# A change to a kernel

A Trainium2 kernel in raw Bass. Each change is traced through the code before it is run; then its result is given, and at the end why.

## The inputs

The reference program's inputs, by name, type and shape:

~~~text
L0_attn_x: float32 [8, 512, 128]
L0_attn_W_qkv: float32 [128, 384]
L0_attn_b_qkv: float32 [384]
L0_attn_W_out: float32 [128, 128]
L0_attn_b_out: float32 [128]
L0_ffn_gate_w: float32 [64, 128]
L0_ffn_gate_b: float32 [64]
L0_ffn_w1: float32 [64, 88, 128]
L0_ffn_w2: float32 [64, 128, 88]
L0_ffn_w3: float32 [64, 88, 128]
L0_ffn_ws1: float32 [176, 128]
L0_ffn_ws2: float32 [128, 176]
L0_ffn_ws3: float32 [176, 128]
~~~

## The kernel

This version passes the check below. Parts that the changes do not touch are left out, as marked.

~~~python
from contextlib import ExitStack
import concourse.bass as bass
from concourse import mybir
ALU = mybir.AluOpType
ACT = mybir.ActivationFunctionType
AX = mybir.AxisListType.X
F32 = mybir.dt.float32
BF16 = mybir.dt.bfloat16
I32 = mybir.dt.int32
P = 128
TOPK = 6
CAP = 64
LN_EPS = 1e-5
FEAT_EPS = 1e-4
DEN_EPS = 1e-6
HEADS = 16
CHUNK = 32
NONE = -32768.0
def macaron_kernel(nc, x, w_qkv, b_qkv, w_out, b_out, gate_wT, gate_b, w1T, w2T, w3T, ws1T, ws2T, ws3T, out):
    B, L, D = x.shape
    T = B * L
    NI = T // P
    NE = gate_wT.shape[1]
    I = w1T.shape[2]
    NS = NE * CAP // P
    E = D // HEADS
    VW = HEADS * (E + 1)
    HV = VW // 2
    NQ = L // P
    NC = P // CHUNK
    RW = 2 * NI + 1
    PER = 7
    NB = -(-NS // PER)
    LEAD = (16, 6)
    NQT = 4
    NG = 4
    GI = NI // NG
    NSH = NI // 4
    EARLY = 4
    BASE_AFTER = EARLY - 2
    QS = float(E) ** -0.5
    NH = 2 * NQ
    STATES = (0, 2, 1)
    AFTER = ((), (0, 1, 2), (3, 4), (5, 6, 7))
    ctx = ExitStack()
    with ctx:
        def sb(name, shape, dt=F32):
            return ctx.enter_context(nc.sbuf_tensor(name, shape, dt))
        def sem(name):
            return ctx.enter_context(nc.semaphore(name))
        rows_d = nc.dram_tensor("rows_d", (T, D), F32, kind="Internal").ap()
        planes_d = [nc.dram_tensor(f"planes{f}_d", (4 * T, D), F32, kind="Internal").ap() for f in range(2)]
        attn_d = nc.dram_tensor("attn_d", (T, D), F32, kind="Internal").ap()
        X = sb("X", [P, NI, D])
        A = sb("A", [P, NI, D])
        XT = sb("XT", [P, T])
        Bb = sb("Bb", [P, NE * RW])
        Cb = sb("Cb", [P, 2 * NI * (NE + 2)])
        Eb = sb("Eb", [P, NE * NI])
        w1s = sb("w1s", [P, NE, I])
# ... lines 61 to 64 left out
        before = sb("before", [P, P])
        causal = sb("causal", [P, CHUNK])
        own = sb("own", [P, VW])
        chm = sb("chm", [P, NC])
        upto = sb("upto", [P, NC])
        hm = sb("hm", [P, 4])
# ... lines 71 to 93 left out
        PL = sb("PL", [P, NI * D])
# ... lines 95 to 99 left out
        R = Bb[:, :].rearrange("p (e r) -> p e r", e=NE)
        Y = Bb[:, 0:NS * D].rearrange("p (s d) -> p s d", s=NS)
        BI = Cb[:, 0:NI * (NE + 2)].rearrange("p (i e) -> p i e", i=NI)
        RP = Cb[:, NI * (NE + 2):2 * NI * (NE + 2)].rearrange("p (i e) -> p i e", i=NI)
        OH = Cb[:, 0:NE * CAP].rearrange("p (e c) -> p e c", e=NE)
        HE = NE // NQT
        GL = [[A_flat[:, 2048 + 512 * (2 * j + k):2560 + 512 * (2 * j + k)].bitcast(BF16)
               .rearrange("p (c e) -> p c e", c=CAP) for k in range(2)] for j in range(2)]
        EX = Eb[:, :].rearrange("p (i e) -> p i e", i=NI)
        M = Eb[:, :].rearrange("p (e i) -> p e i", e=NE)
        CUM = A_flat[:, 0:NE * NI].rearrange("p (e i) -> p e i", e=NE)
        LE = Eb[:, 0:NS * NI].rearrange("p (s i) -> p s i", s=NS)
        XBT = [ring[:, k * P:(k + 1) * P] for k in range(2)]
        o = 2 * P
        SG = [ring[:, o + k * I:o + (k + 1) * I] for k in range(2)]
        o += 2 * I
        GA = [ring[:, o + k * I:o + (k + 1) * I] for k in range(2)]
        o += 2 * I
        GT = [ring[0:I, o + k * P:o + (k + 1) * P] for k in range(2)]
        SHARED_BUFS = []
        for buf in (PL, w3s[:, :, :].rearrange("p e i -> p (e i)")):
            parts = [buf[0:I, 512 * k:512 * k + 512] for k in range(8)]
            SHARED_BUFS.append((parts[0:2], parts[2:4], (parts[4:6], parts[6:8])))
        PR = A_flat[:, 0:4 * L]
        Q4 = A_flat[:, 4 * L:8 * L].rearrange("p (j t) -> p j t", j=4)
        VX = Bb[:, 0:NQ * NC * VW].rearrange("p (q h c f) -> p q h c f", q=NQ, h=HEADS, c=NC)
        o = NQ * NC * VW
        HTB, KT, QT0 = (Bb[:, o + k * L:o + (k + 1) * L] for k in range(3))
        SW = Cb[:, 0:NQ * NC * VW].rearrange("p (q c v) -> p q c v", q=NQ, c=NC)
        VN0 = Cb[:, o:o + NQ * VW]
        o += NQ * VW
        EQ, RQ, AT, OO = (Eb[:, k * L:(k + 1) * L] for k in range(4))
        spare = w3s[:, :, :].rearrange("p e i -> p (e i)")
        QT1, EK, RK = (spare[:, k * L:(k + 1) * L] for k in range(3))
        QT = (QT0, QT1)
        VN = [v.rearrange("p (q h f) -> p q h f", q=NQ, h=HEADS) for v in (VN0, spare[:, 3 * L:3 * L + NQ * VW])]
        KN = spare[:, 4 * L + NQ * VW:4 * L + NQ * VW + NC * L].rearrange("p (c q k) -> p c q k", c=NC, q=NQ)
        AN = ring[:, 0:L].rearrange("p (c k) -> p c k", c=NC)
        bank = [ctx.enter_context(nc.psum_tensor(f"bank{k}", [P, 512], F32)) for k in range(8)]
# ... lines 139 to 187 left out
        PRIMED = 1
# ... lines 189 to 200 left out
        vx_ready = sem("vx_ready")
        kn_ps = sem("kn_ps")
        kn_sb = sem("kn_sb")
        sc_ps = sem("sc_ps")
        sc_sb = sem("sc_sb")
        kv_ps = sem("kv_ps")
        kv_sb = sem("kv_sb")
        sb_ready = sem("sb_ready")
        o_ps = sem("o_ps")
        o_step = sem("o_step")
        an_ready = sem("an_ready")
        anT_ps = sem("anT_ps")
        anT_sb = sem("anT_sb")
        pr_ps = sem("pr_ps")
        oo_ready = sem("oo_ready")
        attn_out = sem("attn_out")
        oo_stored = sem("oo_stored")
        attn_in = [sem(f"attn_in{g}") for g in range(NG)]
        x_blk = x.rearrange("b l d -> (b l) d").rearrange("(p i) d -> p i d", p=P)
        out_blk = out.rearrange("b l d -> (b l) d").rearrange("(p i) d -> p i d", p=P)
        rows_blk = rows_d.rearrange("(p i) d -> p i d", p=P)
        PLANES = (A_flat, PL[:, :], Cb[:, 0:T], Bb[:, 0:T])
        N_SMALL = 12
        SHARED = ((0, 1), (4, 5))
        block = ctx.enter_context(nc.Block())
        @block.sync
        def _(sp):
            for g in range(NG):
                sp.dma_start(X[:, GI * g:GI * g + GI, :], x_blk[:, GI * g:GI * g + GI, :]).then_inc(part_in[g], 16)
            sp.dma_start(gate_s[:, :], gate_wT).then_inc(small_in, 16)
            sp.dma_start(gateb[:, :], gate_b.rearrange("(a e) -> a e", a=1).broadcast_to([P, NE])).then_inc(small_in, 16)
            sp.dma_start(ws1s[:, :], ws1T).then_inc(small_in, 16)
            sp.dma_start(ws3s[:, :], ws3T).then_inc(small_in, 16)
# ... lines 234 to 238 left out
            sp.dma_start(bq[:, 2:3], b_qkv[0:D].rearrange("(p a) -> p a", a=1)).then_inc(small_in, 16)
            sp.dma_start(bv[:, :], b_qkv[2 * D:3 * D].rearrange("(a e) -> a e", a=1).broadcast_to([P, D])).then_inc(small_in, 16)
            sp.dma_start(bo[:, :], b_out.rearrange("(a e) -> a e", a=1).broadcast_to([P, D])).then_inc(small_in, 16)
            def clear_planes(f):
                for k in range(4):
                    dst = planes_d[f][k * T:(k + 1) * T, :].rearrange("(p a i) d -> p a (i d)", p=P, i=4)
                    sp.dma_start(dst, zeros[:, :].unsqueeze(1).broadcast_to([P, NI // 4, 4 * D])).then_inc(planes_zero, 16)
            for dst, src in ((w1s, w1T), (w3s, w3T), (w2s, w2T)):
                sp.dma_start(dst[:, :, :], src).then_inc(w_in, 16)
            for f in range(2):
# ... lines 249 to 262 left out
                if f == 0:
                    clear_planes(1)
                    sp.sem_inc(oo_stored, PRIMED)
                    for b in range(B):
                        sp.wait_ge(oo_ready, PRIMED + b + 1)
                        for q in range(NQ):
                            sp.dma_start(attn_d[b * L + q * P:b * L + (q + 1) * P, :].rearrange("(c t) d -> t c d", t=CHUNK),
                                         OO[32 * q:32 * q + 32, :].rearrange("p (c d) -> p c d", c=NC)).then_inc(attn_out, 16)
                        sp.wait_ge(attn_out, 16 * NQ * (b + 1))
                        sp.sem_inc(oo_stored, 1)
                        rows = slice(P // B * b, P // B * (b + 1))
# ... lines 274 to 285 left out
        def _(pool):
            made = [0]
            def then(ins):
                made[0] += 1
                ins.then_inc(const_step, 1)
                pool.wait_ge(const_step, made[0])
            def keep(t, op, base, pattern, per_partition, fill):
                then(pool.affine_select(out=t, in_=t, compare_op=op, fill=fill, base=base, pattern=pattern,
                                        channel_multiplier=per_partition))
            def count(t, base, pattern, per_partition):
                then(pool.iota(t, pattern=pattern, base=base, channel_multiplier=per_partition,
                               allow_small_or_imprecise_dtypes=True))
# ... lines 298 to 327 left out
            for f in range(2):
                pool.wait_ge(small_in, 16 * N_SMALL)
                for g in range(NG):
                    pool.wait_ge(recip_ready, NG * f + g + 1)
                    tiles = slice(GI * g, GI * g + GI)
                    pool.tensor_tensor(out=R[:, :, NI:2 * NI].rearrange("p e i -> p i e")[:, tiles, :], in0=EX[:, tiles, :],
                                       in1=st[:, 7, tiles].unsqueeze(2).broadcast_to([P, GI, NE]),
                                       op=ALU.mult).then_inc(scores_ready, 1)
                    pool.wait_ge(scores_ready, NG * f + g + 1)
                    pool.tensor_tensor(out=BI[:, tiles, 0:NE], in0=R[:, :, NI:2 * NI].rearrange("p e i -> p i e")[:, tiles, :],
                                       in1=gateb[:, :].unsqueeze(1).broadcast_to([P, GI, NE]), op=ALU.add)\
                        .then_inc(biased, 1)
                def counts():
                    for h in range(NQT):
                        ex = slice(HE * h, HE * h + HE)
                        pool.wait_ge(base_ready, f + 1)
                        pool.tensor_tensor(out=R[:, ex, 0:NI], in0=CUM[:, ex, :],
                                           in1=st2[:, 4, ex].unsqueeze(2).broadcast_to([P, HE, NI]),
                                           op=ALU.add).then_inc(counts_ready, 1)
                def shared_gates(g):
                    SH, H3, HS = SHARED_BUFS[g >= EARLY]
                    for k in range(2):
                        n = (f * NSH + g) * 2 + k
                        pool.wait_ge(sh_copied, 2 * n + 2)
                        if g >= 2:
                            pool.wait_ge(z_ps, f * NSH + g - 1)
                        pool.tensor_tensor(out=HS[g % 2][k], in0=SH[k], in1=H3[k], op=ALU.mult).then_inc(sh_gated, 1)
                for g in range(EARLY):
                    shared_gates(g)
# ... lines 357 to 359 left out
                pool.wait_ge(rows_out, 16 * NG * (f + 1))
                def add(s):
                    if s == 0:
                        pool.wait_ge(planes_zero, 16 * 4 * (f + 1))
                    pool.wait_ge(y_sb, f * NS + s + 1)
                    n = f * (NS // 2) + s // 2
                    if n:
                        pool.wait_ge(added[s % 2], 16 * n)
                    pool.indirect_dma_start(out=planes_d[f], in_=Y[:, s, :], in_offset=None,
                                            out_offset=bass.IndirectOffsetOnAxis(ap=put_i[:, s:s + 1], axis=0),
                                            bounds_check=4 * T - 1, oob_is_err=False,
                                            compute_op=ALU.add).then_inc(added[s % 2], 16)
                fetched = 0
                for s in range(NS):
                    ahead = min(NS, s + 1 + max(LEAD[1], LEAD[0] - s // 2))
                    for t in range(fetched, ahead):
# ... lines 376 to 379 left out
                        pool.indirect_dma_start(out=A[:, t, :], out_offset=None, in_=rows_d,
                                                in_offset=bass.IndirectOffsetOnAxis(ap=tok_i[:, t:t + 1], axis=0),
                                                bounds_check=T - 1, oob_is_err=False).then_inc(gathered[t % 8], 16)
                    fetched = ahead
                    add(s)
                def add_planes(g):
                    cols = slice(g * GI * D, (g + 1) * GI * D)
                    pool.wait_ge(part_in[g], 16 + 64 * (f + 1))
                    pool.tensor_tensor(out=PLANES[2][:, cols], in0=PLANES[2][:, cols], in1=PLANES[3][:, cols],
                                       op=ALU.add).then_inc(planes_added, 1)
                for g in range(EARLY, NSH):
                    if g >= NSH - 2:
# ... lines 392 to 395 left out
                if f == 0:
                    pool.wait_ge(group_ready, NG)
                    pool.sem_inc(vx_ready, PRIMED)
                    def block_diagonal(b, par):
                        pool.wait_ge(v_ready, b + 1)
                        pool.wait_ge(o_ps, PRIMED + b)
                        for c in range(NC):
                            pool.tensor_tensor(out=VX[:, :, :, c, :].rearrange("p q h f -> p (q h) f"),
                                               in0=VN[par].rearrange("p q h f -> p (q h) f"),
                                               in1=chm[:, c:c + 1].unsqueeze(2).broadcast_to([P, NQ * HEADS, E + 1]),
                                               op=ALU.mult).then_inc(vx_ready, 1)
                    with pool.Fori(0, B // 2) as i:
                        block_diagonal(2 * i, 0)
                        block_diagonal(2 * i + 1, 1)
        @block.scalar
        def _(act):
            act.wait_ge(ident_ready, 1)
            def norm(n, token_order, exponentials=None):
                def copies(j):
                    for g in (2 * j, 2 * j + 1):
                        act.wait_ge(xT_ps, n * NSH + g + 1)
                        if token_order:
                            dst = XT[:, :].rearrange("d (p i) -> d i p", i=NI)[:, 4 * g:4 * g + 4, :]
                            src = bank[g % 2][:, :].rearrange("d (i p) -> d i p", i=4)
                        else:
                            dst, src = XT[:, 512 * g:512 * g + 512], bank[g % 2][:, :]
                        act.activation(dst, src, ACT.Copy).then_inc(xT_sb, 1)
                def normalise(j):
                    act.wait_ge(scale_ready, NG * n + j + 1)
                    for i in range(GI * j, GI * j + GI):
                        ins = act.activation(A[:, i, :], X[:, i, :], ACT.Identity, bias=st[:, 1, i:i + 1],
                                             scale=st[:, 4, i:i + 1])
                    ins.then_inc(normed[j], 1)
# ... lines 429 to 442 left out
            def ffn(f):
                def exponentials(g):
                    act.wait_ge(shifted, NG * f + g + 1)
                    for i in range(GI * g, GI * g + GI):
                        ins = act.activation(EX[:, i, :], bank[2 + g][:, (i % GI) * NE:(i % GI + 1) * NE], ACT.Exp,
                                             bias=st[:, 5, i:i + 1], accum_out=st[:, 6, i:i + 1])
                    ins.then_inc(exp_done, 1)
                norm(2 * f, False, exponentials)
                for g in range(2, NG):
                    exponentials(g)
                def shared_copies(g):
                    SH, H3, HS = SHARED_BUFS[g >= EARLY]
                    for k in range(2):
                        n = (f * NSH + g) * 2 + k
                        b1, b3 = SHARED[k]
                        act.wait_ge(sh_ps, n + 1)
                        if n >= 2:
                            act.wait_ge(sh_gated, n - 1)
                        act.activation(SH[k], bank[b1][0:I, :], ACT.Silu).then_inc(sh_copied, 1)
                        act.activation(H3[k], bank[b3][0:I, :], ACT.Copy).then_inc(sh_copied, 1)
                def shared_add(g):
                    act.wait_ge(z_ps, f * NSH + g + 1)
                    act.activation(X[:, 4 * g:4 * g + 4, :].rearrange("p i d -> p (i d)"), bank[7][:, :], ACT.Copy,
                                   scale=0.5).then_inc(z_added, 1)
                def shared(first, last):
                    for g in range(first, last + 1):
                        if g < last:
                            shared_copies(g)
                        if g > first:
                            shared_add(g - 1)
                shared(0, EARLY)
                def copy_xbT(s):
                    act.wait_ge(xbT_ps, f * NS + s + 1)
                    if s >= 2:
                        act.wait_ge(h_ps, f * NS + s - 1)
                    act.activation(XBT[s % 2], bank[(0, 5)[s % 2]][:, 0:P], ACT.Copy).then_inc(xbT_sb, 1)
                def silu(s):
                    act.wait_ge(h_ps, f * NS + s + 1)
                    if s >= 2:
                        act.wait_ge(gated, f * NS + s - 1)
                    act.activation(SG[s % 2], bank[2 + s % 2][:, 0:I], ACT.Silu)\
                        .then_inc(silu_done, 1)
                def copy_gT(s):
                    act.wait_ge(gT_ps, f * NS + s + 1)
                    if s >= 2:
                        act.wait_ge(y_ps, f * NS + s - 1)
                    act.activation(GT[s % 2], bank[(1, 6)[s % 2]][0:I, 0:P], ACT.Copy).then_inc(gT_sb, 1)
                for s in range(NS + 3):
                    if s < NS:
                        copy_xbT(s)
                    if 1 <= s <= NS:
                        silu(s - 1)
                    if 2 <= s <= NS + 1:
                        copy_gT(s - 2)
                shared(EARLY, NSH)
# ... lines 498 to 504 left out
            def slice_h(b):
                act.wait_ge(v_ps, PRIMED + b)
                act.activation(HTB, XT[:, bass.ds(b * L, L)], ACT.Copy).then_inc(hTb_sb, 1)
            def features(b):
                act.wait_ge(qT_ps, b + 1)
                act.wait_ge(q_ready, PRIMED + b)
                act.activation(EQ, bank[0][:, :], ACT.Exp, bias=bq[:, 2:3], scale=QS).then_inc(q_read, 1)
                act.activation(RQ, bank[0][:, :], ACT.Relu, bias=bq[:, 2:3], scale=QS).then_inc(q_read, 1)
                act.wait_ge(kT_ps, b + 1)
                act.wait_ge(k_ready, PRIMED + b)
                act.activation(EK, bank[1][:, :], ACT.Exp, bias=bq[:, 1:2]).then_inc(k_read, 1)
                act.activation(RK, bank[1][:, :], ACT.Relu, bias=bq[:, 1:2]).then_inc(k_read, 1)
            def split_q(b, par):
                act.wait_ge(q_ready, PRIMED + b + 1)
                act.wait_ge(sc_ps, PRIMED + 4 * b)
                for j in range(4):
                    act.activation(Q4[:, j, :], QT[par], ACT.Copy, scale=hm[:, j:j + 1]).then_inc(q4_ready, 1)
            def copy_kn(b):
                act.wait_ge(kn_ps, b + 1)
                act.wait_ge(kv_ps, PRIMED + NH * b)
                for c in range(NC):
                    act.activation(KN[:, c, :, :].rearrange("p q k -> p (q k)"), bank[3][:, :], ACT.Copy,
                                   scale=upto[:, c:c + 1]).then_inc(kn_sb, 1)
            def copy_anT(b):
                act.wait_ge(anT_ps, PRIMED + b + 1)
                act.wait_ge(pr_ps, PRIMED + b)
                act.activation(AT, bank[3][:, :], ACT.Copy).then_inc(anT_sb, 1)
            def step(b, par, first=False, last=False):
                if not last:
                    features(b + 1)
                    if not (isinstance(b, int) and b + 2 >= B):
                        slice_h(b + 2)
                if not first:
                    copy_anT(b - 1)
                if not last:
                    split_q(b + 1, 1 - par)
                    copy_kn(b + 1)
# ... lines 542 to 556 left out
        def _(pe):
            pe.wait_ge(ident_ready, 1)
            def xT(n, g):
                pe.wait_ge(normed[g // 2], n + 1)
                if g >= 2:
                    pe.wait_ge(xT_sb, n * NSH + g - 1)
                for i in range(4 * g, 4 * g + 4):
                    ins = pe.transpose(bank[g % 2][:, (i % 4) * P:(i % 4 + 1) * P], A[:, i, :], ident[:, :])
                ins.then_inc(xT_ps, 1)
            def ffn(f):
                def logits(g):
                    pe.wait_ge(xT_sb, 2 * f * NSH + 2 * g + 2)
                    for i in range(8 * g, 8 * g + 8):
                        ins = pe.matmul(bank[2 + g][:, (i % 8) * NE:(i % 8 + 1) * NE], XT[:, i * P:(i + 1) * P],
                                        gate_s[:, :], start=True, stop=True)
                    ins.then_inc(logits_ps, 1)
# ... lines 573 to 581 left out
                def shared_hidden(g, k):
                    n = (f * NSH + g) * 2 + k
                    if g == 0 and k == 1:
                        pe.wait_ge(exp_done, NG * (f + 1))
                    if g == EARLY:
                        pe.wait_ge(y_sb, (f + 1) * NS)
                    if g:
                        pe.wait_ge(sh_copied, 2 * (n - 1))
                    for w, bk in zip((ws1s, ws3s), SHARED[k]):
                        ins = pe.matmul(bank[bk][0:I, :], w[:, k * I:(k + 1) * I], XT[:, 512 * g:512 * g + 512],
                                        start=True, stop=True)
                    ins.then_inc(sh_ps, 1)
                def shared_out(g):
                    n = f * NSH + g
                    if n:
                        pe.wait_ge(z_added, n)
                    pe.matmul(bank[7][:, :], twice[:, :], X[:, 4 * g:4 * g + 4, :].rearrange("p i d -> p (i d)"),
                              start=True, stop=False, skip_group_check=True)
                    pe.wait_ge(sh_gated, 2 * n + 2)
                    for i in range(4):
                        for k in range(2):
                            ins = pe.matmul(bank[7][:, i * D:(i + 1) * D], SHARED_BUFS[g >= EARLY][2][g % 2][k][:, i * P:(i + 1) * P], ws2s[:, k, :],
                                            start=False, stop=(k == 1), skip_group_check=True)
                    ins.then_inc(z_ps, 1)
                def base():
                    pe.wait_ge(totals, f + 1)
                    pe.matmul(bank[6][:, 0:NE], before[:, :], st2[:, 1, :], start=True, stop=True).then_inc(base_ps, 1)
                def look_up():
                    for s in range(NS):
# ... lines 611 to 636 left out
                def looked_up(bk):
                    pe.wait_ge(slots_ready, NB * f + bk - 1)
                def xb_turn(s):
                    if s == 1:
                        looked_up(5)
                    pe.wait_ge(gathered[s % 8], 16 * (f * (NS // 8) + s // 8 + 1))
                    if s >= 2:
                        pe.wait_ge(xbT_sb, f * NS + s - 1)
                    pe.transpose(bank[(0, 5)[s % 2]][:, 0:P], A[:, s, :], ident[:, :]).then_inc(xbT_ps, 1)
                def hidden(s):
                    pe.wait_ge(xbT_sb, f * NS + s + 1)
                    if s < 2:
                        looked_up(2 + s)
                    if s >= 2:
                        pe.wait_ge(gated, f * NS + s - 1)
                    for w, off in ((w1s, 0), (w3s, I)):
                        for k in range(2):
                            ins = pe.matmul(bank[2 + s % 2][CAP * k:CAP * k + CAP, off:off + I], XBT[s % 2][:, CAP * k:CAP * k + CAP],
                                            w[:, 2 * s + k, :], start=True, stop=True)
                    ins.then_inc(h_ps, 1)
                def g_turn(s):
                    pe.wait_ge(gated, f * NS + s + 1)
                    if s == 1:
                        looked_up(6)
                    if s >= 2:
                        pe.wait_ge(gT_sb, f * NS + s - 1)
                    pe.transpose(bank[(1, 6)[s % 2]][0:I, 0:P], GA[s % 2], ident[:, :]).then_inc(gT_ps, 1)
                def expert_out(s):
                    pe.wait_ge(gT_sb, f * NS + s + 1)
                    if s >= 2:
                        pe.wait_ge(y_sb, f * NS + s - 1)
                    for k in range(2):
                        ins = pe.matmul(bank[(4, 7)[s % 2]][CAP * k:CAP * k + CAP, 0:D], GT[s % 2][:, CAP * k:CAP * k + CAP],
                                        w2s[:, 2 * s + k, :], start=True, stop=True)
                    ins.then_inc(y_ps, 1)
# ... lines 672 to 686 left out
            ffn(0)
            for g in range(NSH):
                xT(1, g)
            pe.wait_ge(xT_sb, 2 * NSH)
            for s in (v_ps, sc_ps, kv_ps, pr_ps, o_ps, anT_ps):
                pe.sem_inc(s, PRIMED)
            def project(b):
                pe.wait_ge(hTb_sb, b + 1)
                if not (isinstance(b, int) and b == 0):
                    pe.wait_ge(kv_sb, PRIMED + NH * (b - 1))
                    pe.wait_ge(q_read, 2 * b)
                    pe.wait_ge(v_ready, b)
                    pe.wait_ge(k_read, 2 * b)
                pe.matmul(bank[0][:, :], wqkv[:, 0:D], HTB, start=True, stop=True).then_inc(qT_ps, 1)
                pe.matmul(bank[1][:, :], wqkv[:, D:2 * D], HTB, start=True, stop=True).then_inc(kT_ps, 1)
                for q in range(NQ):
                    ins = pe.matmul(bank[2][:, q * D:(q + 1) * D], HTB[:, q * P:(q + 1) * P], wqkv[:, 2 * D:3 * D],
                                    start=True, stop=True)
                ins.then_inc(v_ps, 1)
            def turn_k(b):
                if not (isinstance(b, int) and b == 0):
                    pe.wait_ge(oo_ready, PRIMED + b - 1)
                pe.wait_ge(k_ready, PRIMED + b + 1)
                for q in range(NQ):
                    ins = pe.transpose(bank[3][:, q * P:(q + 1) * P], KT[:, q * P:(q + 1) * P], ident[:, :])
                ins.then_inc(kn_ps, 1)
            def turn_out(b):
                if not (isinstance(b, int) and b == B - 1):
                    pe.wait_ge(kn_sb, PRIMED + NC * (b + 2))
                pe.wait_ge(an_ready, 2 * (b + 1))
                for c in range(NC):
                    ins = pe.transpose(bank[3][:, c * P:(c + 1) * P], AN[:, c, :], ident[:, :])
                ins.then_inc(anT_ps, 1)
            def project_out(b):
                pe.wait_ge(anT_sb, b + 1)
                for c in range(NC):
                    ins = pe.matmul(bank[3][:, c * D:(c + 1) * D], AT[:, c * P:(c + 1) * P], wout[:, :],
                                    start=True, stop=True)
                ins.then_inc(pr_ps, 1)
            def step(b, par, first=False, last=False):
                if not last:
                    project(b + 1)
                pe.wait_ge(q4_ready, 4 * b + 4)
                pe.wait_ge(k_ready, PRIMED + b + 1)
                if not first:
                    turn_out(b - 1)
                for g in range(4):
                    rows = slice(32 * g, 32 * g + 32)
                    for q in range(NQ):
                        for c in range(NC):
                            t0 = q * P + c * CHUNK
                            ins = pe.matmul(bank[4 + g][CHUNK * c:CHUNK * c + CHUNK, q * P:(q + 1) * P]
                                            .rearrange("p (j t) -> p j t", j=4),
                                            KT[rows, t0:t0 + CHUNK], Q4[rows, :, t0:t0 + CHUNK],
                                            start=True, stop=True)
                    ins.then_inc(sc_ps, 1)
                    if g == 1:
                        pe.wait_ge(kn_sb, PRIMED + NC * (b + 1))
                        if last:
                            pe.wait_ge(v_ready, b + 1)
                        else:
                            pe.wait_ge(v_ready, b + 2)
                            pe.wait_ge(q_read, 2 * (b + 2))
                            pe.wait_ge(k_read, 2 * (b + 2))
                    for m in AFTER[g]:
                        q = m // 2
                        if m >= len(STATES):
                            pe.wait_ge(kv_sb, PRIMED + NH * b + m + 1 - len(STATES))
                        for k in range(1 if m == NH - 1 else 2):
                            ins = pe.matmul(bank[STATES[m % len(STATES)]][:, k * VW:(k + 1) * VW], KN[:, 2 * (m % 2) + k, q, :],
                                            VN[par][:, q, :, :].rearrange("p h f -> p (h f)"), start=True, stop=True)
                        ins.then_inc(kv_ps, 1)
                if not first:
                    project_out(b - 1)
                pe.wait_ge(vx_ready, PRIMED + NC * (b + 1))
                pe.wait_ge(sc_sb, 4 * b + 4)
                for h in range(HEADS):
                    ob = bank[4 + h // 8][:, 0:NC * HV].rearrange("p (c h f) -> p c h f", c=NC, h=8)
                    for q in range(NQ):
                        o = (h // 4) * L + q * P + (h % 4) * CHUNK
                        pe.matmul(ob[32 * q:32 * q + 32, :, h % 8, :], PR[:, o:o + CHUNK],
                                  VX[:, q, h, :, :], start=(h % 8 == 0), stop=False, skip_group_check=True)
                pe.wait_ge(kv_sb, PRIMED + NH * (b + 1))
                pe.wait_ge(sb_ready, (NQ - 1) * (b + 1))
                for half in range(2):
                    for c in range(NC):
                        for q in range(NQ):
                            if q + c == 0:
                                continue
                            t0 = q * P + c * CHUNK
                            before_c = SW[:, q, c - 1, :] if c else SW[:, q - 1, NC - 1, :]
                            ins = pe.matmul(bank[4 + half][32 * q:32 * q + 32, c * HV:(c + 1) * HV], QT[par][:, t0:t0 + CHUNK],
                                            before_c[:, half * HV:(half + 1) * HV], start=False, stop=True, skip_group_check=True)
                ins.then_inc(o_ps, 1)
                if not last:
                    turn_k(b + 1)
            project(0)
            turn_k(0)
            step(0, 0, first=True)
            with pe.Fori(0, (B - 2) // 2) as i:
                step(2 * i + 1, 1)
                step(2 * i + 2, 0)
            step(B - 1, 1, last=True)
            turn_out(B - 1)
            project_out(B - 1)
            ffn(1)
        @block.vector
        def _(dve):
            steps = [0]
            def then(ins):
                steps[0] += 1
                ins.then_inc(dve_step, 1)
                dve.wait_ge(dve_step, steps[0])
            def over(v, n):
                return v.unsqueeze(2).broadcast_to([P, v.shape[1], n])
            dve.memset(zeros[:, :], 0.0).then_inc(zero_set, 1)
            dve.memset(top8[:, :, :], 0.0)
# ... lines 804 to 821 left out
                def stats(g):
                    for i in range(GI * g, GI * g + GI):
                        ins = dve.bn_stats(bn[:, i, :], X[:, i, :])
                    then(ins)
                    for i in range(GI * g, GI * g + GI):
                        ins = dve.bn_aggr(mv[:, i, :], bn[:, i, :])
                    ins.then_inc(stats_ready, 1)
                def scales(g):
                    dve.wait_ge(std_ready, NG * n + g + 1)
                    cols = slice(GI * g, GI * g + GI)
                    then(dve.reciprocal(st[:, 4, cols], st[:, 3, cols]))
                    dve.scalar_tensor_tensor(st[:, 1, cols], mv[:, cols, 0], -1.0, st[:, 4, cols], ALU.mult, ALU.mult)\
                        .then_inc(scale_ready, 1)
# ... lines 835 to 847 left out
            def ffn(f):
# ... lines 849 to 852 left out
                def shift(g):
                    dve.wait_ge(logits_ps, NG * f + g + 1)
                    lg = bank[2 + g][:, :].rearrange("p (i e) -> p i e", i=GI)
                    tiles = slice(GI * g, GI * g + GI)
                    then(dve.tensor_reduce(st[:, 6, tiles], lg, AX, ALU.max))
                    dve.tensor_scalar(st[:, 5, tiles], st[:, 6, tiles], -1.0, None, ALU.mult).then_inc(shifted, 1)
                def total(g):
                    dve.wait_ge(exp_done, NG * f + g + 1)
                    tiles = slice(GI * g, GI * g + GI)
                    dve.reciprocal(st[:, 7, tiles], st[:, 6, tiles]).then_inc(recip_ready, 1)
                def top(g):
                    dve.wait_ge(biased, NG * f + g + 1)
                    tiles = slice(GI * g, GI * g + GI)
                    for i in range(GI * g, GI * g + GI):
                        ins = dve.max(top8[:, i, :], BI[:, i, 0:NE])
                    then(ins)
                    dve.memset(top8[:, tiles, TOPK:TOPK + 1], -1e30)
                    then(dve.memset(top8[:, tiles, TOPK + 1:TOPK + 2], -2e30))
                    for i in range(GI * g, GI * g + GI):
                        ins = dve.match_replace(RP[:, i, :], top8[:, i, :], BI[:, i, :], -3e30)
                    return ins
# ... lines 874 to 900 left out
                def one_hot(h):
                    ex = slice(HE * h, HE * h + HE)
                    c_h = slot_ce[:, :, ex]
                    ge, lt = GL[h % 2]
                    if h >= 2:
                        dve.wait_ge(table_ready, NQT * f + h - 1)
                    dve.tensor_tensor(ge, c_h, bnd[:, 0:1, ex].broadcast_to([P, CAP, HE]), ALU.is_ge)
                    then(dve.tensor_tensor(lt, c_h, bnd[:, 1:2, ex].broadcast_to([P, CAP, HE]), ALU.is_lt))
                    dve.tensor_tensor(OH[:, ex, :].rearrange("p e c -> p c e"), ge, lt, ALU.mult).then_inc(table_ready, 1)
                def slots(b):
                    ss = slice(PER * b, min(PER * b + PER, NS))
# ... lines 912 to 919 left out
                    dve.tensor_copy(tok_i[:, ss], sl[:, 1, ss])
                    dve.tensor_tensor(put_i[:, ss], sl[:, 1, ss], plane0[:, ss], ALU.add).then_inc(tokens_ready, 1)
                    then(dve.tensor_tensor(LE[:, ss, :], LE[:, ss, :], bk[:, :, NI:2 * NI], ALU.mult))
                    dve.tensor_reduce(sl[:, 2, ss], LE[:, ss, :], AX, ALU.add).then_inc(slots_ready, 1)
                one_hot(0)
                for h in range(1, NQT):
# ... lines 926 to 930 left out
                def gate(s):
                    dve.wait_ge(silu_done, f * NS + s + 1)
                    if s >= 2:
                        dve.wait_ge(gT_ps, f * NS + s - 1)
                    dve.tensor_tensor(GA[s % 2], SG[s % 2], bank[2 + s % 2][:, I:2 * I], ALU.mult).then_inc(gated, 1)
                def weigh(s):
                    dve.wait_ge(y_ps, f * NS + s + 1)
                    dve.tensor_scalar(Y[:, s, :], bank[(4, 7)[s % 2]][:, 0:D], sl[:, 2, s:s + 1], 0.5,
                                      ALU.mult, ALU.mult).then_inc(y_sb, 1)
                for s in range(NS + 3):
                    if 1 <= s <= NS:
# ... lines 942 to 946 left out
            for v in VN:
                then(dve.memset(v, 1.0))
            for s in (q_ready, k_ready, kv_sb, oo_ready):
                dve.sem_inc(s, PRIMED)
            def feature(b, k, e, r, dst, last_readers):
                dve.wait_ge((q_read, k_read)[k], 2 * (b + 1))
                dve.tensor_scalar(e, e, 1.0, FEAT_EPS, ALU.min, ALU.add).then_inc(phi_step, 1)
                dve.wait_ge(phi_step, 2 * b + k + 1)
                dve.wait_ge(*last_readers)
                dve.tensor_tensor(dst, e, r, ALU.add).then_inc((q_ready, k_ready)[k], 1)
            def value(b, par):
                dve.wait_ge(v_ps, PRIMED + b + 1)
                if not (isinstance(b, int) and b < 2):
                    dve.wait_ge(vx_ready, PRIMED + NC * (b - 1))
                    dve.wait_ge(kv_ps, PRIMED + NH * (b - 1))
                dve.tensor_tensor(VN[par][:, :, :, 0:E],
                                  bank[2][:, :].rearrange("p (q h f) -> p q h f", q=NQ, h=HEADS),
                                  bv[:, :].rearrange("p (h f) -> p h f", h=HEADS).unsqueeze(1)
                                  .broadcast_to([P, NQ, HEADS, E]), ALU.add).then_inc(v_ready, 1)
            def q_feature(b, par):
                n = PRIMED if isinstance(b, int) and b < 2 else PRIMED + b - 1
                feature(b, 0, EQ, RQ, QT[par], (o_ps, n))
            def k_feature(b):
                feature(b, 1, EK, RK, KT, (sc_ps, PRIMED + 4 * b))
            def project_bias(b):
                dve.wait_ge(pr_ps, PRIMED + b + 1)
                dve.wait_ge(oo_stored, PRIMED + b)
                dve.tensor_tensor(OO.rearrange("p (c d) -> p c d", c=NC),
                                  bank[3][:, :].rearrange("p (c d) -> p c d", c=NC),
                                  bo[:, :].unsqueeze(1).broadcast_to([P, NC, D]), ALU.add).then_inc(oo_ready, 1)
            def step(b, par, first=False, last=False):
                if not last:
                    value(b + 1, 1 - par)
                    q_feature(b + 1, 1 - par)
                for g in range(4):
                    dve.wait_ge(sc_ps, PRIMED + 4 * b + g + 1)
                    if g == 0:
                        dve.wait_ge(o_ps, PRIMED + b)
                    dve.tensor_tensor(PR[:, g * L:(g + 1) * L].rearrange("p (n t) -> p n t", t=CHUNK),
                                      bank[4 + g][:, :].rearrange("p (n t) -> p n t", t=CHUNK),
                                      causal[:, :].unsqueeze(1).broadcast_to([P, L // CHUNK, CHUNK]),
                                      ALU.mult).then_inc(sc_sb, 1)
                    for m in AFTER[g]:
                        q = m // 2
                        n = 1 if m == NH - 1 else 2
                        dve.wait_ge(kv_ps, PRIMED + NH * b + m + 1)
                        dve.tensor_tensor(SW[:, q, 2 * (m % 2):2 * (m % 2) + n, :],
                                          bank[STATES[m % len(STATES)]][:, 0:n * VW].rearrange("p (c v) -> p c v", c=n),
                                          own[:, :].unsqueeze(1).broadcast_to([P, n, VW]), ALU.mult).then_inc(kv_sb, 1)
                        if q and m % 2:
                            n = NC if q < NQ - 1 else NC - 1
                            dve.wait_ge(kv_sb, PRIMED + NH * b + 2 * q + 2)
                            if q > 1:
                                dve.wait_ge(sb_ready, (NQ - 1) * b + q - 1)
                            dve.tensor_tensor(SW[:, q, 0:n, :], SW[:, q, 0:n, :],
                                              SW[:, q - 1, NC - 1:NC, :].broadcast_to([P, n, VW]), ALU.add).then_inc(sb_ready, 1)
                if not last:
                    k_feature(b + 1)
                if not first:
                    project_bias(b - 1)
                dve.wait_ge(o_ps, PRIMED + b + 1)
                if not first:
                    dve.wait_ge(anT_ps, PRIMED + b)
                for k in range(2):
                    ob = bank[4 + k][:, 0:NC * HV].rearrange("p (n f) -> p n f", f=E + 1)
                    den = top8[:, 8 * k:8 * k + 4, :].rearrange("p a b -> p (a b)")
                    rec = top8[:, 8 * k + 4:8 * k + 8, :].rearrange("p a b -> p (a b)")
                    dve.tensor_scalar(den, ob[:, :, E], DEN_EPS, None, ALU.add).then_inc(o_step, 1)
                    dve.wait_ge(o_step, 4 * b + 2 * k + 1)
                    dve.reciprocal(rec, den).then_inc(o_step, 1)
                    dve.wait_ge(o_step, 4 * b + 2 * k + 2)
                    dve.tensor_tensor(AN[:, :, k * 8 * E:(k + 1) * 8 * E].rearrange("p c (h f) -> p c h f", h=8),
                                      bank[4 + k][:, 0:NC * HV].rearrange("p (c h f) -> p c h f", c=NC, h=8)[:, :, :, 0:E],
                                      rec.rearrange("p (c h) -> p c h", c=NC).unsqueeze(3)
                                      .broadcast_to([P, NC, 8, E]), ALU.mult).then_inc(an_ready, 1)
            value(0, 0)
            q_feature(0, 0)
# ... lines 1024 to 1032 left out
def kernel(**inputs):
# ... lines 1034 to 1056 left out
    for name, v in laid.items():
        v = _np.ascontiguousarray(v)
        arrays[f"in_{name}"] = v
        args.append(nc.dram_tensor(f"in_{name}", v.shape, _mybir.dt.from_np(v.dtype), kind="ExternalInput").ap())
    out = nc.dram_tensor("out_x", laid["x"].shape, _mybir.dt.from_np(laid["x"].dtype), kind="ExternalOutput").ap()
# ... lines 1062 to 1065 left out
~~~

## The check

Each version is built for the chip and then run in the instruction-level simulator with its race detector on. The run must end, and the outputs must be finite and agree with the reference within bounds. A version can fail by a data race, a semaphore race, a deadlock, NaN or inf, wrong values, a read of memory that it has not written, or a refusal by the build. The simulator fills memory that was never written with NaN and refuses most reads of bytes that still belong to an earlier tile.

## Change 1, to the kernel above

~~~diff
--- before.py
+++ after.py
@@ -26,6 +26,7 @@
     E = D // HEADS
     VW = HEADS * (E + 1)
     HV = VW // 2
+    GW = 4 * (E + 1)
     NQ = L // P
     NC = P // CHUNK
     RW = 2 * NI + 1
@@ -39,9 +40,8 @@
     EARLY = 4
     BASE_AFTER = EARLY - 2
     QS = float(E) ** -0.5
-    NH = 2 * NQ
     STATES = (0, 2, 1)
-    AFTER = ((), (0, 1, 2), (3, 4), (5, 6, 7))
+    AFTER = ((), (0, 1), (2,), (3,))
     ctx = ExitStack()
     with ctx:
         def sb(name, shape, dt=F32):
@@ -125,7 +125,7 @@
         VX = Bb[:, 0:NQ * NC * VW].rearrange("p (q h c f) -> p q h c f", q=NQ, h=HEADS, c=NC)
         o = NQ * NC * VW
         HTB, KT, QT0 = (Bb[:, o + k * L:o + (k + 1) * L] for k in range(3))
-        SW = Cb[:, 0:NQ * NC * VW].rearrange("p (q c v) -> p q c v", q=NQ, c=NC)
+        SW = Cb[:, 0:NQ * NC * GW].rearrange("p (q c v) -> p q c v", q=NQ, c=NC)
         VN0 = Cb[:, o:o + NQ * VW]
         o += NQ * VW
         EQ, RQ, AT, OO = (Eb[:, k * L:(k + 1) * L] for k in range(4))
@@ -521,7 +521,7 @@
                     act.activation(Q4[:, j, :], QT[par], ACT.Copy, scale=hm[:, j:j + 1]).then_inc(q4_ready, 1)
             def copy_kn(b):
                 act.wait_ge(kn_ps, b + 1)
-                act.wait_ge(kv_ps, PRIMED + NH * b)
+                act.wait_ge(kv_ps, PRIMED + NQ * b)
                 for c in range(NC):
                     act.activation(KN[:, c, :, :].rearrange("p q k -> p (q k)"), bank[3][:, :], ACT.Copy,
                                    scale=upto[:, c:c + 1]).then_inc(kn_sb, 1)
@@ -693,7 +693,7 @@
             def project(b):
                 pe.wait_ge(hTb_sb, b + 1)
                 if not (isinstance(b, int) and b == 0):
-                    pe.wait_ge(kv_sb, PRIMED + NH * (b - 1))
+                    pe.wait_ge(kv_sb, PRIMED + NQ * (b - 1))
                     pe.wait_ge(q_read, 2 * b)
                     pe.wait_ge(v_ready, b)
                     pe.wait_ge(k_read, 2 * b)
@@ -748,13 +748,15 @@
                             pe.wait_ge(v_ready, b + 2)
                             pe.wait_ge(q_read, 2 * (b + 2))
                             pe.wait_ge(k_read, 2 * (b + 2))
-                    for m in AFTER[g]:
-                        q = m // 2
-                        if m >= len(STATES):
-                            pe.wait_ge(kv_sb, PRIMED + NH * b + m + 1 - len(STATES))
-                        for k in range(1 if m == NH - 1 else 2):
-                            ins = pe.matmul(bank[STATES[m % len(STATES)]][:, k * VW:(k + 1) * VW], KN[:, 2 * (m % 2) + k, q, :],
-                                            VN[par][:, q, :, :].rearrange("p h f -> p (h f)"), start=True, stop=True)
+                    for q in AFTER[g]:
+                        if q >= len(STATES):
+                            pe.wait_ge(kv_sb, PRIMED + NQ * b + q + 1 - len(STATES))
+                        for c in range(NC if q < NQ - 1 else NC - 1):
+                            for j in range(4):
+                                ins = pe.matmul(bank[STATES[q % len(STATES)]][32 * j:32 * j + 32, c * GW:(c + 1) * GW],
+                                                KN[:, c, q, 32 * j:32 * j + 32],
+                                                VN[par][:, q, 4 * j:4 * j + 4, :].rearrange("p h f -> p (h f)"),
+                                                start=True, stop=True)
                         ins.then_inc(kv_ps, 1)
                 if not first:
                     project_out(b - 1)
@@ -766,17 +768,19 @@
                         o = (h // 4) * L + q * P + (h % 4) * CHUNK
                         pe.matmul(ob[32 * q:32 * q + 32, :, h % 8, :], PR[:, o:o + CHUNK],
                                   VX[:, q, h, :, :], start=(h % 8 == 0), stop=False, skip_group_check=True)
-                pe.wait_ge(kv_sb, PRIMED + NH * (b + 1))
+                pe.wait_ge(kv_sb, PRIMED + NQ * (b + 1))
                 pe.wait_ge(sb_ready, (NQ - 1) * (b + 1))
-                for half in range(2):
+                for g in range(4):
+                    rows = slice(32 * g, 32 * g + 32)
                     for c in range(NC):
                         for q in range(NQ):
                             if q + c == 0:
                                 continue
                             t0 = q * P + c * CHUNK
-                            before_c = SW[:, q, c - 1, :] if c else SW[:, q - 1, NC - 1, :]
-                            ins = pe.matmul(bank[4 + half][32 * q:32 * q + 32, c * HV:(c + 1) * HV], QT[par][:, t0:t0 + CHUNK],
-                                            before_c[:, half * HV:(half + 1) * HV], start=False, stop=True, skip_group_check=True)
+                            before_c = SW[rows, q, c - 1, :] if c else SW[rows, q - 1, NC - 1, :]
+                            o = c * HV + (g % 2) * GW
+                            ins = pe.matmul(bank[4 + g // 2][32 * q:32 * q + 32, o:o + GW], QT[par][rows, t0:t0 + CHUNK],
+                                            before_c, start=False, stop=True, skip_group_check=True)
                 ins.then_inc(o_ps, 1)
                 if not last:
                     turn_k(b + 1)
@@ -958,7 +962,7 @@
                 dve.wait_ge(v_ps, PRIMED + b + 1)
                 if not (isinstance(b, int) and b < 2):
                     dve.wait_ge(vx_ready, PRIMED + NC * (b - 1))
-                    dve.wait_ge(kv_ps, PRIMED + NH * (b - 1))
+                    dve.wait_ge(kv_ps, PRIMED + NQ * (b - 1))
                 dve.tensor_tensor(VN[par][:, :, :, 0:E],
                                   bank[2][:, :].rearrange("p (q h f) -> p q h f", q=NQ, h=HEADS),
                                   bv[:, :].rearrange("p (h f) -> p h f", h=HEADS).unsqueeze(1)
@@ -986,20 +990,19 @@
                                       bank[4 + g][:, :].rearrange("p (n t) -> p n t", t=CHUNK),
                                       causal[:, :].unsqueeze(1).broadcast_to([P, L // CHUNK, CHUNK]),
                                       ALU.mult).then_inc(sc_sb, 1)
-                    for m in AFTER[g]:
-                        q = m // 2
-                        n = 1 if m == NH - 1 else 2
-                        dve.wait_ge(kv_ps, PRIMED + NH * b + m + 1)
-                        dve.tensor_tensor(SW[:, q, 2 * (m % 2):2 * (m % 2) + n, :],
-                                          bank[STATES[m % len(STATES)]][:, 0:n * VW].rearrange("p (c v) -> p c v", c=n),
-                                          own[:, :].unsqueeze(1).broadcast_to([P, n, VW]), ALU.mult).then_inc(kv_sb, 1)
-                        if q and m % 2:
-                            n = NC if q < NQ - 1 else NC - 1
-                            dve.wait_ge(kv_sb, PRIMED + NH * b + 2 * q + 2)
+                    for q in AFTER[g]:
+                        n = NC if q < NQ - 1 else NC - 1
+                        dve.wait_ge(kv_ps, PRIMED + NQ * b + q + 1)
+                        dve.tensor_tensor(SW[:, q, 0:n, :].rearrange("p c (j f) -> p c j f", j=4),
+                                          bank[STATES[q % len(STATES)]][:, 0:n * GW].rearrange("p (c j f) -> p c j f", c=n, j=4),
+                                          hm[:, :].unsqueeze(1).unsqueeze(3).broadcast_to([P, n, 4, E + 1]),
+                                          ALU.mult).then_inc(kv_sb, 1)
+                        if q:
+                            dve.wait_ge(kv_sb, PRIMED + NQ * b + q + 1)
                             if q > 1:
                                 dve.wait_ge(sb_ready, (NQ - 1) * b + q - 1)
                             dve.tensor_tensor(SW[:, q, 0:n, :], SW[:, q, 0:n, :],
-                                              SW[:, q - 1, NC - 1:NC, :].broadcast_to([P, n, VW]), ALU.add).then_inc(sb_ready, 1)
+                                              SW[:, q - 1, NC - 1:NC, :].broadcast_to([P, n, GW]), ALU.add).then_inc(sb_ready, 1)
                 if not last:
                     k_feature(b + 1)
                 if not first:
~~~

### Trace

1. The diff, hunk by hunk.
 - `GW = 4 * (E + 1)` is added. `NH` is removed. `AFTER` becomes `((), (0, 1), (2,), (3,))`.
 - `SW` becomes `[P, NQ, NC, GW]` at the start of `Cb`.
 - ACT `copy_kn`, PE `project` and DVE `value` count `kv_ps`/`kv_sb` by `NQ`.
 - PE states: one per q, in bank `STATES[q % 3]`, built from 32-column slices of `KN` and four heads of `VN`.
 - PE inter-chunk product: four row groups `g` of `QT` and `SW`, into `bank[4 + g // 2]`.
 - DVE masks states with `hm` instead of `own`, then adds the previous q's last state.

2. Shapes. The `KN` view and the `bank[0][:, :]` copies give L = 512, so NQ = 4 and NC = 4. `PL` cut into eight 512-column parts and the four-tile groups of 512 columns fit D = 128, so E = 8, VW = 144, HV = 72 and GW = 36. `SW` shrinks from 2304 to 576 columns, while `o = NQ * NC * VW` still places `VN0` at 2304. No overlap arises.

3. Is each state the right matrix? For j = 0, `KN[:, c, q, 0:32]` has K = 128 tokens and M = 32 features. `VN[par][:, q, 0:4, :]` is 36 contiguous columns. The output goes to partitions 0:32, columns 36c to 36c+36. For j = 3, features 96:128 meet heads 12 to 15 at partitions 96:128. The last q has c = 0, 1, 2, and 3·36 = 108 columns. The largest extent is 144, inside a bank. All 128 partitions of the columns that DVE reads are written.

4. Does `hm` mask correctly? Its fill lines are left out. Its printed use is `Q4[:, j, :]` scaled by `hm[:, j:j + 1]`, contracted over `KT[rows]` for head 4g + j. That requires one where (p mod 32)//8 = j, which is exactly the mask needed inside a 36-column state. `hm` was already read by ACT in `split_q`. The DVE reads depend on `kv_ps`, and PE reaches those matmuls only after `q4_ready`, so the masks exist by then. The operand has three free dimensions, as `bv` has in `value`; one tensor input is PSUM and the output is SBUF fp32. This is legal.

5. Bank reuse in states. q = 0, 1, 2, 3 use banks 0, 2, 1, 0. Before q = 3 PE waits for `kv_sb >= 1 + 4b + 1`, the read of q = 0. For b = 0 that is 2; for b = 5 it is 22. Before q = 0 the waits at `g == 1` cover `q_read`, `v_ready` and `k_read`, so the projections for b + 1 are out of banks 0, 2 and 1. `project(b + 1)` waits for `kv_sb >= 1 + 4b`, all reads of block b − 1. These close.

6. Could the new order deadlock? PE issues scores 0 and 1, then states 0 and 1. DVE at g = 1 takes both. PE then issues score 2, state 2, score 3, and waits for DVE's read of state 0. That read needs only `kv_ps` 1 + 4b + 1, already issued. No cycle. In the last step `v_ready` is waited at b + 1, unchanged.

7. Counts. `kv_ps` rises 4 per block on the last matmul of each q; the Trainium skill's tensor-engine page says matmuls complete in program order, so one increment at the end covers all column tiles. `kv_sb` rises 4. `sb_ready` rises 3, for q = 1, 2, 3. The add for q = 1 waits for `kv_sb >= 1 + 4b + 2`, both inputs. The add for q = 2 waits for `sb_ready >= 3b + 1`, and q = 3 for 3b + 2. PE waits for 3(b + 1). The next block's `SW` writes follow DVE's `o_ps` wait. `copy_kn` needs `kv_ps` 1 + 4b, all of block b − 1's reads of `KN`. The counts close.

8. Is unwritten `SW` read? `SW[:, 3, 3]` is never written. The reads are c − 1 ≤ 2 for q = 3, and q − 1 ≤ 2 with chunk 3. None touches it.

9. Values of the inter product. Group g contracts features 32g to 32g+31, stored at `SW` partitions 32g. Columns are `c * 72 + (g % 2) * 36` in bank 4 + g//2, which is heads 4g to 4g+3. The within-chunk matmuls at h % 8 == 0 clear each quadrant and set bits on all 288 columns, so `start=False` adds. The sums agree with the old ones, whose other features were zeroed by `own`.

10. Does tiling by rows keep these PE writes apart? Formerly `QT[par][:, t0:t0 + CHUNK]` had K = 128. Now `QT[par][rows, ...]` with `SW[rows, ...]` has K = 32 at partition 32g, thus row tile g. At g = 0 the last writes are c = 3, q = 0..3 into bank 4, columns 216:252. Immediately after, g = 1 starts with c = 0, q = 1 into bank 4, partitions 32:64, columns 36:72. g = 0's c = 3, q = 1 wrote the same quadrant three instructions before. The same happens in bank 5 between g = 2 and g = 3. There is no wait between; `o_ps` is incremented only at the end.

11. Does queue order close it? The Trainium skill's PSUM page says different row tiles may not access one bank at the same time, that software must synchronise them, and that two TensorE writes from different row tiles of one tiling mode into one bank × quadrant raise a collision at four or more fp32 columns; here there are 36. The tensor-engine page says differing row tiles run with starts about 4 ns apart. In-order completion therefore does not exclude overlap. The printed score matmuls, by contrast, give each row group its own bank `4 + g`. Disjoint columns do not help, since the rule is by bank. This suspicion stays open.

12. Remaining places. Whether a left-out line still names `NH` cannot be told. `own` merely loses its printed reader. Start partitions of `QT` and `SW` match for every g, 96 included.

13. Weighing. Values, counts and masks hold. The one fault found is the unordered pair of row tiles in bank 4, then in bank 5, met first in block 0. It follows from the hardware rule; whether the simulator's detector tracks two writes of one engine is less certain. The forecast is a PSUM bank conflict.

Verdict before the run: it fails with a data race (chance of passing: 42 in 100).

### Result

The version failed with a data race.

~~~text
PsumBankConflict: PSUM bank conflict (core 0): PE WRITE(bank4) and the earlier PE WRITE(bank4) both use PSUM bank 4, partitions 32-63, and nothing orders them: the earlier instruction is PE instruction #738 and engine PE is only synchronized with PE instructions through #661. PSUM collision: two Tensor Engine matmuls from different row tiles (stationary operands at SBUF partitions 0 and 32, tiling mode 32x32) write the same PSUM bank quadrant (partitions 32-63 and 32-63) without ordering. The PE array runs different row tiles of one tiling mode concurrently; on trn2 this is NRT error 1004 (PSUM_COLLISION) at 4 or more fp32 columns per matmul and silently wrong sums at 1-2 columns.
Prior Instruction I-3364 :  PE Matmult out=[dt.float32@bank4_set+16600:[[512, 32], [1, 36]]] in=[dt.float32@Cb_set+216:[[4224, 32], [1, 36]], dt.float32@Bb_set+3552:[[4160, 32], [1, 32]]] start_tensor_calc=False stop_tensor_calc=True tile_size=(32, 32) tile_position=(0, 32) 
Current Instruction I-3367 :  PE Matmult out=[dt.float32@bank4_set+16420:[[512, 32], [1, 36]]] in=[dt.float32@Cb_set+135276:[[4224, 32], [1, 36]], dt.float32@Bb_set+136576:[[4160, 32], [1, 32]]] start_tensor_calc=False stop_tensor_calc=True tile_size=(32, 32) tile_position=(32, 32) 
~~~

## Trying a fix

Steps 10 and 11 found this: #738 (I-3364, Cb_set+216, tile_position (0, 32)) is group 0 at c = 3, q = 1; I-3367, tile_position (32, 32), is group 1 at c = 0. Each odd group needs a wait on its predecessor; bank 5 has the same pair.

~~~diff
--- before.py
+++ after.py
@@ -208,4 +208,5 @@
         sb_ready = sem("sb_ready")
         o_ps = sem("o_ps")
+        inter_ps = sem("inter_ps")
         o_step = sem("o_step")
         an_ready = sem("an_ready")
@@ -773,4 +774,6 @@
                 for g in range(4):
                     rows = slice(32 * g, 32 * g + 32)
+                    if g % 2:
+                        pe.wait_ge(inter_ps, 2 * b + g // 2 + 1)
                     for c in range(NC):
                         for q in range(NQ):
@@ -782,4 +785,6 @@
                             ins = pe.matmul(bank[4 + g // 2][32 * q:32 * q + 32, o:o + GW], QT[par][rows, t0:t0 + CHUNK],
                                             before_c, start=False, stop=True, skip_group_check=True)
+                    if g % 2 == 0:
+                        ins.then_inc(inter_ps, 1)
                 ins.then_inc(o_ps, 1)
                 if not last:
~~~

Groups 0 and 2 each increment inter_ps at their last matmul, so groups 1 and 3 wait for 2b + 1 and 2b + 2. The increments already precede the waits in PE order, so no deadlock arises. The next block's scores follow turn_out, whose an_ready wait rests on o_ps. The risks are one more semaphore and a value fault that the conflict hid, mainly the unprinted fill of hm; both look small. Chance of passing: 88 in 100.

The patched version passed the check.

The run confirms that the two waits remove the reported conflict and that no value fault lay behind it; the patched version was not run on a chip. This cures the fault: every quadrant write of group 0 completes before group 1, and likewise for groups 2 and 3 in bank 5. It gives up the overlap of those neighbours. Neither wait was tested alone. The forecast's doubt about `hm` rested on its left-out fill.

## Why change 1 failed

The deciding rule is printed in the message and in the Trainium skill's PSUM page: different row tiles may not write one bank quadrant concurrently, and disjoint columns do not help.

Before the change, the inter-chunk matmuls contracted over all 128 partitions, so they used no separate row tiles, and queue order was enough for these banks.

On a chip, harm is to be expected: the page measured error 1004 at four or more fp32 columns, and here there are 36.

The trace in hindsight. The forecast was right. Steps 10 and 11 decided it, naming the bank, the quadrant, both column ranges and the distance of three instructions, as I-3364 and I-3367 confirm. Step 9 is loose where it says matmuls "at h % 8 == 0 clear each quadrant and set bits on all 288 columns". Each such matmul sets 4·9 = 36 columns; the other seven heads of its bank set the remaining 252. Its conclusion that `start=False` adds still holds. Step 4 inferred `hm` from its use, since the fill is left out; the pass of the patched version supports that reading. Step 12 left open whether an unseen line names `NH`; the build got through. The result settles step 13's doubt whether the detector tracks two writes of one engine.

To carry over. When a matmul's contraction is cut into row slices, so that matmuls of one tiling mode use different row tiles, check that no two of these row tiles write the same PSUM bank quadrant without a completion wait or an explicit drain between them, even at disjoint columns and even when other matmuls are issued in between.
